# Attention stage: context accumulation shifted one chunk later with two alternating accumulator column ranges, and the context-row store moved into the next step

A Trainium2 kernel in raw Bass, reviewed for correctness before it was run.

## The reference

~~~python
import numpy as np
import jax
import jax.numpy as jnp
def _softmax(x, axis=-1):
    return jax.nn.softmax(x, axis=axis)
def _gelu(x):
    return jax.nn.gelu(x, approximate=True)
def _silu(x):
    return jax.nn.silu(x)
def _sigmoid(x):
    return jax.nn.sigmoid(x)
def _layernorm(x, axis=-1, eps=1e-05):
    m = jnp.mean(x, axis=axis, keepdims=True)
    v = jnp.var(x, axis=axis, keepdims=True)
    return (x - m) / jnp.sqrt(v + eps)
def _scatter_add(tgt, idx, src, axis=0):
    return tgt.at[idx].add(src)
def _segment_sum(src, seg, n):
    return jax.ops.segment_sum(src, seg, n)
kernel_name = 'mk_adj_seq_d1_adj_r2_db3cd1'
def setup_inputs(seed: int=0):
    np.random.seed(seed)
    _w = jnp.asarray
    def _rec_inputs():
        import jax
        import jax.numpy as jnp
        _gk = jax.random.key(seed)
        x = -0.0005207 + 1.001 * jax.random.normal(jax.random.fold_in(_gk, 1), (4096, 256), jnp.float32)
        _a = jax.random.bernoulli(jax.random.fold_in(_gk, 2), 0.00195312, (4096, 4096))
        adj = _a.astype(jnp.int32)
        return (x, adj)
    x, adj = _rec_inputs()
    def _L0_gnn_setup():
        import jax, jax.numpy as jnp
        import numpy as np
        D_MODEL = 256
        N_HEADS = 8
        D_K = D_MODEL // N_HEADS
        D_FF = 1024
        N = 2048
        EPS = 1e-05
        def _layer_norm(x, g, b):
            mu = jnp.mean(x, axis=-1, keepdims=True)
            var = jnp.mean(jnp.square(x - mu), axis=-1, keepdims=True)
            return (x - mu) * jax.lax.rsqrt(var + EPS) * g + b
        key = jax.random.key(seed)
        ks = jax.random.split(key, 16)
        s = 1.0 / np.sqrt(D_MODEL)
        sf = 1.0 / np.sqrt(D_FF)
        inp = {'h': jax.random.normal(ks[0], (N, D_MODEL), dtype=jnp.float32), 'adj': jax.random.randint(ks[1], (N, N), 0, 2, dtype=jnp.int32), 'Wq': jax.random.uniform(ks[2], (D_MODEL, D_MODEL), jnp.float32, -s, s), 'bq': jnp.zeros((D_MODEL,), jnp.float32), 'Wk': jax.random.uniform(ks[3], (D_MODEL, D_MODEL), jnp.float32, -s, s), 'bk': jnp.zeros((D_MODEL,), jnp.float32), 'Wv': jax.random.uniform(ks[4], (D_MODEL, D_MODEL), jnp.float32, -s, s), 'bv': jnp.zeros((D_MODEL,), jnp.float32), 'Wo': jax.random.uniform(ks[5], (D_MODEL, D_MODEL), jnp.float32, -s, s), 'bo': jnp.zeros((D_MODEL,), jnp.float32), 'W1': jax.random.uniform(ks[6], (D_FF, D_MODEL), jnp.float32, -s, s), 'b1': jnp.zeros((D_FF,), jnp.float32), 'W2': jax.random.uniform(ks[7], (D_MODEL, D_FF), jnp.float32, -sf, sf), 'b2': jnp.zeros((D_MODEL,), jnp.float32), 'ln1_g': jnp.ones((D_MODEL,), jnp.float32), 'ln1_b': jnp.zeros((D_MODEL,), jnp.float32), 'ln2_g': jnp.ones((D_MODEL,), jnp.float32), 'ln2_b': jnp.zeros((D_MODEL,), jnp.float32)}
        return inp
    _L0_gnn_all = _L0_gnn_setup()
    _L0_gnn_in = {k: v for k, v in _L0_gnn_all.items() if k in ('Wq', 'bq', 'Wk', 'bk', 'Wv', 'bv', 'Wo', 'bo', 'W1', 'b1', 'W2', 'b2', 'ln1_g', 'ln1_b', 'ln2_g', 'ln2_b')}
    del _L0_gnn_all
    return {'x': x, 'adj': adj, 'L0_gnn_Wq': _L0_gnn_in['Wq'], 'L0_gnn_bq': _L0_gnn_in['bq'], 'L0_gnn_Wk': _L0_gnn_in['Wk'], 'L0_gnn_bk': _L0_gnn_in['bk'], 'L0_gnn_Wv': _L0_gnn_in['Wv'], 'L0_gnn_bv': _L0_gnn_in['bv'], 'L0_gnn_Wo': _L0_gnn_in['Wo'], 'L0_gnn_bo': _L0_gnn_in['bo'], 'L0_gnn_W1': _L0_gnn_in['W1'], 'L0_gnn_b1': _L0_gnn_in['b1'], 'L0_gnn_W2': _L0_gnn_in['W2'], 'L0_gnn_b2': _L0_gnn_in['b2'], 'L0_gnn_ln1_g': _L0_gnn_in['ln1_g'], 'L0_gnn_ln1_b': _L0_gnn_in['ln1_b'], 'L0_gnn_ln2_g': _L0_gnn_in['ln2_g'], 'L0_gnn_ln2_b': _L0_gnn_in['ln2_b']}
def reference(x, adj, L0_gnn_Wq, L0_gnn_bq, L0_gnn_Wk, L0_gnn_bk, L0_gnn_Wv, L0_gnn_bv, L0_gnn_Wo, L0_gnn_bo, L0_gnn_W1, L0_gnn_b1, L0_gnn_W2, L0_gnn_b2, L0_gnn_ln1_g, L0_gnn_ln1_b, L0_gnn_ln2_g, L0_gnn_ln2_b):
    import jax
    import jax.numpy as jnp
    def _L0_gnn_ref(h, adj, Wq, bq, Wk, bk, Wv, bv, Wo, bo, W1, b1, W2, b2, ln1_g, ln1_b, ln2_g, ln2_b):
        import jax, jax.numpy as jnp
        import numpy as np
        D_MODEL = 256
        N_HEADS = 8
        D_K = D_MODEL // N_HEADS
        D_FF = 1024
        N = 2048
        EPS = 1e-05
        def _layer_norm(x, g, b):
            mu = jnp.mean(x, axis=-1, keepdims=True)
            var = jnp.mean(jnp.square(x - mu), axis=-1, keepdims=True)
            return (x - mu) * jax.lax.rsqrt(var + EPS) * g + b
        n = h.shape[0]
        mask = adj.astype(jnp.float32) + jnp.eye(n, dtype=jnp.float32)
        q = (h @ Wq.T + bq).reshape(n, N_HEADS, D_K)
        k = (h @ Wk.T + bk).reshape(n, N_HEADS, D_K)
        v = (h @ Wv.T + bv).reshape(n, N_HEADS, D_K)
        scores = jnp.einsum('nhd,mhd->hnm', q, k) / jnp.sqrt(jnp.float32(D_K))
        scores = jnp.where(mask[None, :, :] == 0, jnp.float32(-1000000000.0), scores)
        attn = jax.nn.softmax(scores, axis=-1)
        ctx = jnp.einsum('hnm,mhd->nhd', attn, v).reshape(n, D_MODEL)
        attn_out = ctx @ Wo.T + bo
        h1 = _layer_norm(h + attn_out, ln1_g, ln1_b)
        ff = jax.nn.relu(h1 @ W1.T + b1) @ W2.T + b2
        h2 = _layer_norm(h1 + ff, ln2_g, ln2_b)
        return h2
    x = _L0_gnn_ref(x, adj, L0_gnn_Wq, L0_gnn_bq, L0_gnn_Wk, L0_gnn_bk, L0_gnn_Wv, L0_gnn_bv, L0_gnn_Wo, L0_gnn_bo, L0_gnn_W1, L0_gnn_b1, L0_gnn_W2, L0_gnn_b2, L0_gnn_ln1_g, L0_gnn_ln1_b, L0_gnn_ln2_g, L0_gnn_ln2_b)
    return x
_drawn_inputs = setup_inputs
def setup_inputs(seed=0):
    import zlib
    import numpy as np
    out = dict(_drawn_inputs(seed))
    spreads = {'L0_gnn_bq': (0.0, 0.8),
     'L0_gnn_bk': (0.0, 0.8),
     'L0_gnn_bv': (0.0, 0.1),
     'L0_gnn_bo': (0.0, 0.1),
     'L0_gnn_b1': (0.0, 0.1),
     'L0_gnn_b2': (0.0, 0.1),
     'L0_gnn_ln1_g': (1.0, 0.2),
     'L0_gnn_ln1_b': (0.0, 0.1),
     'L0_gnn_ln2_g': (1.0, 0.2),
     'L0_gnn_ln2_b': (0.0, 0.1)}
    factors = {}
    for name, (base, spread) in spreads.items():
        noise = np.random.default_rng([zlib.crc32(name.encode()), seed]).standard_normal(out[name].shape)
        drawn = base * np.exp(spread * noise) if base else spread * noise
        out[name] = jnp.asarray(drawn.astype(out[name].dtype))
    for name, factor in factors.items():
        out[name] = (out[name] * factor).astype(out[name].dtype)
    return out
~~~

## The kernel before

This version passed the check below.

Parts that the change does not touch are left out, as marked.

~~~python
import concourse.bass as bass
from concourse import mybir
from contextlib import ExitStack
def build_gnn_layer(nc, x, adj, Wq, bq, Wk, bk, Wv, bv, Wo, bo, W1, b1, W2, b2,
                    ln1_g, ln1_b, ln2_g, ln2_b, out):
    fp32, fp32r, bf16, i32 = (mybir.dt.float32, mybir.dt.float32r, mybir.dt.bfloat16, mybir.dt.int32)
    ALU, ACT, AX = mybir.AluOpType, mybir.ActivationFunctionType, mybir.AxisListType
    ds = bass.ds
    N, D = x.shape
    FF = W1.shape[0]
    P = 128
    BANK = 512
    HEADS, DK = 8, 32
    GROUP = P // DK
    GROUPS = HEADS // GROUP
    HALVES = 4
    KB = D // P
    FB = FF // P
    TILES = N // P
    SUB = BANK // P
    BLOCKS = N // BANK
    SCALE = float(DK) ** -0.5
    MASKED = -1.0e9 / SCALE
    LOWEST = -3.0e38
    EPS = 1e-5
    k_halves = nc.dram_tensor("k_halves", (HALVES, D, N), fp32, kind="Internal").ap()
    q_halves = nc.dram_tensor("q_halves", (HALVES, D, N), fp32, kind="Internal").ap()
    ctx_dram = nc.dram_tensor("ctx_rows", (N, D), fp32, kind="Internal").ap()
# ... lines 29 to 35 left out
    def allocators(stack):
        def sb(name, shape, dt=fp32):
            return stack.enter_context(nc.sbuf_tensor(name, shape, dt))
        def bank(name):
            return stack.enter_context(nc.psum_tensor(name, [P, BANK], fp32))
        def sem(name):
            return stack.enter_context(nc.semaphore(name))
# ... lines 43 to 46 left out
    with whole:
# ... lines 48 to 50 left out
        with ExitStack() as stage:
# ... lines 52 to 80 left out
            PAIRS = BLOCKS // 2
            STORES = 4 * HALVES
# ... lines 83 to 86 left out
            def wait_reused(eng, semaphore, value):
                if not isinstance(value, int) or value > 0:
                    eng.wait_ge(semaphore, value)
            block = stage.enter_context(nc.Block())
# ... lines 91 to 98 left out
            def _(sp):
# ... lines 100 to 107 left out
                def pair(i):
                    first = isinstance(i, int)
                    for par in range(2):
                        wait_reused(sp, x_turned, 4 * i + 2 * par - 2 if not first else 0)
                        sp.dma_start(x_rows[par][:, :, :], token_block(x, 2 * i + par)).then_inc(x_in[par], 16)
                    for par in range(2):
                        cols = ds((2 * i + par) * BANK, BANK)
                        for o in range(4):
# ... lines 116 to 122 left out
                            elif o == 0:
                                wait_then_add(sp, high_ready, high_next, 1)
                            else:
                                sp.wait_ge(high_ready, high_next)
                            for r in high_at:
                                sp.dma_start(dst[r, rows, cols],
                                             high[par][o][:, :].bitcast(fp32)).then_inc(halves_stored[par], 16)
                            if first:
                                sp.wait_ge(low_ready, n + 1)
                            else:
                                if o > 0:
                                    sp.reg_alu(high_next, high_next, 1, ALU.add)
                                sp.wait_ge(low_ready, low_next)
                            for r in low_at:
                                sp.dma_start(dst[r, rows, cols],
                                             low[par][o][:, :].bitcast(fp32)).then_inc(halves_stored[par], 16)
                            if not first:
                                sp.reg_alu(low_next, low_next, 1, ALU.add)
                pair(0)
# ... lines 142 to 188 left out
            @block.scalar
            def _(act):
                for w in range(3):
                    act.wait_ge(w_turned, w + 1)
                    nc.scalar.activation(w_cols[w][:, :, :].rearrange("p c n -> p (c n)"), w_ps[w % 2][:, :],
                                         ACT.Copy).then_inc(w_copied, 1)
                act.wait_ge(bias_in, 64)
                def pair(i):
                    for par in range(2):
                        wait_reused(act, v_done, 4 * i + 2 * par - 2)
                        for c in range(KB):
                            act.wait_ge(x_turned, 4 * i + 2 * par + c + 1)
                            nc.scalar.activation(x_cols[par][:, c, :], x_ps[c][:, :], ACT.Copy).then_inc(x_copied, 1)
                        wait_reused(act, halves_stored[par], 16 * STORES * i)
                        for o in range(4):
                            bias = (bias_k, bias_q)[o // KB]
                            act.wait_ge(qk_done, 8 * i + 4 * par + o + 1)
                            nc.scalar.activation(high[par][o][:, :], qk_ps[o % 2][:, :], ACT.Identity,
                                                 bias=bias[:, o % KB:o % KB + 1]).then_inc(high_ready, 1)
                pairwise(act, pair)
            @block.vector
            def _(dve):
# ... lines 211 to 228 left out
        with ExitStack() as stage:
            sb, bank, sem = allocators(stage)
            CHUNKS = N // BANK
            CONV = 1024
            CONVS = N // CONV
            SCORES, TURNS = 2, 4
            UNITS = TILES * HEADS
            STEPS = 8
            k_stack = [sb(f"k_stack{h}", [P, N], fp32r) for h in range(GROUP)]
            q_stack = [sb(f"q_stack{i}", [P, GROUP, P], fp32r) for i in range(2)]
            exps = [sb(f"exps{i}", [P, N]) for i in range(4)]
            mask = [sb(f"mask{i}", [P, N], bf16) for i in range(2)]
# ... lines 241 to 244 left out
            turned_sb = [sb(f"turned_sb{i}", [P, BANK]) for i in range(4)]
            part_max = sb("part_max", [P, 2, CHUNKS])
            row_max = sb("row_max", [P, 2])
            neg_max = sb("neg_max", [P, 4])
            half_sums = sb("half_sums", [P, 4, 2])
            row_sum = sb("row_sum", [P, 4])
            inv_sum = sb("inv_sum", [P, 4])
            fold = sb("fold", [P, DK])
            ctx_cols = sb("ctx_cols", [P, P])
            ctx_rows = [sb(f"ctx_rows{i}", [P, P]) for i in range(2)]
            score_ps = [bank(f"score_ps{i}") for i in range(SCORES)]
            turn_ps = [bank(f"turn_ps{i}") for i in range(TURNS)]
            ctx_ps = bank("ctx_ps")
            fold_ps = bank("fold_ps")
            k_in = [sem(f"k_in{h}") for h in range(GROUP)]
            q_in = [sem(f"q_in{i}") for i in range(2)]
            adj_in = [sem(f"adj_in{i}") for i in range(2)]
            diag_in = sem("diag_in")
            adj_used = sem("adj_used")
            diag_step = sem("diag_step")
            mask_ready = sem("mask_ready")
            scored = sem("scored")
            masked = sem("masked")
            max_found = sem("max_found")
            max_ready = sem("max_ready")
            exped = sem("exped")
            turned = sem("turned")
            act_copied = sem("act_copied")
            dve_copied = sem("dve_copied")
            weighed = sem("weighed")
            ctx_copied = sem("ctx_copied")
            folded = sem("folded")
            sum_found = sem("sum_found")
            inv_ready = sem("inv_ready")
            normed = sem("normed")
            ctx_stored = [sem(f"ctx_stored{i}") for i in range(2)]
            fold_made = sem("fold_made")
            DVE_GROUPS = (0, 4)
            ACT_GROUPS = tuple(c for c in range(CHUNKS) if c not in DVE_GROUPS)
            def wait_copied(eng, unit, c):
                if c in DVE_GROUPS:
                    eng.wait_ge(dve_copied, len(DVE_GROUPS) * unit + DVE_GROUPS.index(c) + 1)
                else:
                    eng.wait_ge(act_copied, len(ACT_GROUPS) * unit + ACT_GROUPS.index(c) + 1)
            def every_step(eng, step, ahead_of_loop=None):
                for u in range(2):
                    step(u, u, u)
                half = UNITS // GROUPS
                for g in range(GROUPS):
                    first = 2 if g == 0 else g * half + 2
                    for u in range(first, first + STEPS - 2 if g == 0 else first + 6):
                        step(u, u % STEPS, u)
                    start = g * half + STEPS
                    if ahead_of_loop:
                        ahead_of_loop(start)
                    with eng.Fori(0, (half - STEPS) // STEPS) as i:
                        for j in range(STEPS):
                            step(start + STEPS * i + j, j, None)
                    if g < GROUPS - 1:
                        for u in range((g + 1) * half, (g + 1) * half + 2):
                            step(u, u % STEPS, u)
                for u in range(UNITS, UNITS + 4):
                    step(u, u % STEPS, u)
            def has(u, lag):
                return not isinstance(u, int) or 0 <= u - lag < UNITS
            def group_of(n, lag):
                return 0 if n - lag < UNITS // GROUPS else 1
            block = stage.enter_context(nc.Block())
            @block.sync
            def _(sp):
                def load_k(g):
                    for h in range(GROUP):
                        if g:
                            sp.wait_ge(scored, CHUNKS * (g * UNITS // GROUPS - GROUP + h + 1))
                        rows = ds((g * GROUP + h) * DK, DK)
                        for r in range(HALVES):
                            sp.dma_start(k_stack[h][r * DK:(r + 1) * DK, :].bitcast(fp32), k_halves[r, rows, :]).then_inc(k_in[h], 16)
                adj_used_next = expected(sp)
                def load_tile(g, tg, par, first):
                    t = g * TILES + tg
                    if not first:
                        sp.wait_ge(scored, CHUNKS * GROUP * (t - 1))
                    for r in range(HALVES):
                        src = q_halves[r, g * P:(g + 1) * P, ds(tg * P, P)].rearrange("(h d) n -> d h n", d=DK)
                        sp.dma_start(q_stack[par][r * DK:(r + 1) * DK, :, :].bitcast(fp32), src).then_inc(q_in[par], 16)
                    if not (first and par == 0):
                        sp.wait_ge(mask_ready, t)
                    sp.dma_start(adj_diag[:, :], adj[ds(tg * P, P), ds(tg * P, P)]).then_inc(diag_in, 16)
                    for c in range(CONVS):
                        if not isinstance(t, int):
                            wait_then_add(sp, adj_used, adj_used_next, 1)
                        elif t > 0 or c >= 2:
                            sp.wait_ge(adj_used, CONVS * t + c - 1)
                        sp.dma_start(adj_part[c % 2][:, :],
# ... lines 339 to 351 left out
            def _(pool):
                added_next, ready_next, masked_next = expected(pool), expected(pool), expected(pool)
                adj_in_next = [expected(pool) for _ in range(2)]
                def convert_tile(g, tg, par, first):
                    t = g * TILES + tg
                    looped = not isinstance(t, int)
                    pool.wait_ge(diag_in, 16 * t + 16)
                    pool.wait_ge(diag_step, 3 * t + 1)
                    nc.gpsimd.tensor_tensor(adj_diag[:, :], adj_diag[:, :], ident_i[:, :],
                                            ALU.add).then_inc(diag_step, 1)
                    if looped:
                        wait_then_add(pool, mask_ready, ready_next, 1)
                        wait_then_add(pool, diag_step, added_next, 3)
                    else:
                        pool.wait_ge(diag_step, 3 * t + 2)
                        if t > 0:
# ... lines 368 to 370 left out
                    for c in range(CONVS):
                        if looped:
                            wait_then_add(pool, adj_in[c % 2], adj_in_next[c % 2], 16)
                            wait_then_add(pool, masked, masked_next,
                                          CHUNKS // CONVS if c < CONVS - 1
                                          else CHUNKS * GROUP - (CONVS - 1) * CHUNKS // CONVS)
                        else:
                            pool.wait_ge(adj_in[c % 2], 16 * (CONVS // 2) * t + 16 * (c // 2) + 16)
                            if t >= 2:
                                pool.wait_ge(masked, last_use(t) + (c + 1) * CHUNKS // CONVS)
                        nc.gpsimd.tensor_scalar(mask[par][:, c * CONV:(c + 1) * CONV], adj_part[c % 2][:, :],
                                                0.0, MASKED, ALU.is_equal, ALU.mult).then_inc(adj_used, 1)
# ... lines 383 to 387 left out
                def last_use(t):
                    return CHUNKS * (GROUP * (t - 1) - 1)
                for g in range(GROUPS):
                    for par in range(2):
# ... lines 392 to 394 left out
                    pool.reg_mov(added_next, 3 * t + 2)
                    pool.reg_mov(masked_next, last_use(t) + CHUNKS // CONVS)
                    for k in range(2):
                        pool.reg_mov(adj_in_next[k], 16 * (CONVS // 2) * t + 16)
                    with pool.Fori(1, TILES // 2) as i:
                        for par in range(2):
                            convert_tile(g, 2 * i + par, par, False)
            @block.tensor
            def _(pe):
                def step(u, m, n):
                    h = m % GROUP
                    par = m // GROUP
                    for c in range(CHUNKS):
                        if has(u, 0):
                            if c == 0 and h == 0:
                                pe.wait_ge(q_in[par], 8 * (u - m) + 16 * HALVES)
                            if c == 0 and n is not None and n % (UNITS // GROUPS) < GROUP:
                                pe.wait_ge(k_in[h], 16 * HALVES * (group_of(n, 0) + 1))
                            if n is None or n > 0 or c >= SCORES:
                                pe.wait_ge(masked, CHUNKS * u + c - SCORES + 1)
                            nc.tensor.matmul(score_ps[c % SCORES][:, :], q_stack[par][:, h, :],
                                             k_stack[h][:, c * BANK:(c + 1) * BANK],
                                             start=True, stop=True).then_inc(scored, 1)
                        if has(u, 2):
                            v = u - 2
                            if c % (CHUNKS // 2) == 0:
                                pe.wait_ge(exped, 2 * v + c // (CHUNKS // 2) + 1)
                            if c >= TURNS:
                                wait_copied(pe, v, c - TURNS)
                            elif n is None or n > 2:
                                wait_copied(pe, v - 1, c + CHUNKS - TURNS)
                            for j in range(SUB):
                                kt = c * SUB + j
                                last = nc.tensor.transpose(turn_ps[c % TURNS][:, j * P:(j + 1) * P],
                                                           exps[(m - 2) % 4][:, kt * P:(kt + 1) * P], ident[:, :])
                            last.then_inc(turned, 1)
                        lag, gr = (2, c - 2) if c >= 2 else (3, c + CHUNKS - 2)
                        if has(u, lag):
                            v = u - lag
                            wait_copied(pe, v, gr)
                            if gr == 0:
                                if n is None or n > 2:
                                    pe.wait_ge(ctx_copied, v)
                            head = (m - lag) % GROUP
                            for j in range(SUB):
                                kt = gr * SUB + j
                                last = nc.tensor.matmul(
                                    ctx_ps[j * DK:(j + 1) * DK, 0:P],
                                    v_heads(n, lag, kt, head),
                                    turned_sb[gr % 4][:, j * P:(j + 1) * P],
                                    start=(gr == 0), stop=(gr == CHUNKS - 1), tile_position=(0, j * DK))
                            last.then_inc(weighed, 1)
                        if c == 4 and has(u, 3):
                            v = u - 3
                            pe.wait_ge(ctx_copied, v + 1)
                            if n is None or n > 3:
                                pe.wait_ge(normed, v)
                            nc.tensor.matmul(fold_ps[:, 0:DK], ctx_cols[:, :], fold[:, :],
                                             start=True, stop=True).then_inc(folded, 1)
                loop_group = [0]
                def v_heads(n, lag, kt, head):
                    g = group_of(n, lag) if n is not None else loop_group[0]
                    f = (g * GROUP + head) * DK
                    return v_sb[:, kt, f:f + DK]
                def counted(u, m, n):
                    if n is not None:
                        loop_group[0] = group_of(n, 0)
                    step(u, m, n)
                pe.wait_ge(fold_made, GROUP)
                every_step(pe, counted)
            @block.scalar
            def _(act):
                def step(u, m, n):
                    for half in range(2):
                        if has(u, 1):
                            v, b = u - 1, (m - 1) % 4
                            if half == 0:
                                act.wait_ge(max_ready, v + 1)
                            cols = slice(half * N // 2, (half + 1) * N // 2)
                            nc.scalar.activation(exps[b][:, cols], exps[b][:, cols], ACT.Exp,
                                                 bias=neg_max[:, b:b + 1], scale=SCALE,
                                                 accum_out=half_sums[:, b, half:half + 1]).then_inc(exped, 1)
                        if has(u, 2):
                            v = u - 2
                            for c in ACT_GROUPS:
                                if c // (CHUNKS // 2) != half:
                                    continue
                                act.wait_ge(turned, CHUNKS * v + c + 1)
                                if n is None or n > 2 or c >= 4:
                                    act.wait_ge(weighed, CHUNKS * v + c - 3)
                                nc.scalar.activation(turned_sb[c % 4][:, :], turn_ps[c % TURNS][:, :],
                                                     ACT.Copy).then_inc(act_copied, 1)
                    if m % GROUP == 3 and (n is None or n >= 7):
                        act.wait_ge(normed, u - 3)
                        par = ((m - 7) % STEPS) // GROUP
                        store(u - 7, n, par)
                def store(v, n, par):
                    g = group_of(n, 7) if n is not None else loop_group[0]
                    row = (v - g * (UNITS // GROUPS)) * (P // GROUP)
                    act.dma_start(ctx_dram[ds(row, P), g * P:(g + 1) * P],
                                  ctx_rows[par][:, :]).then_inc(ctx_stored[par], 16)
                loop_group = [0]
                def counted(u, m, n):
                    if n is not None:
                        loop_group[0] = group_of(n, 0)
                    step(u, m, n)
                every_step(act, counted)
                for par in range(2):
                    act.wait_ge(ctx_stored[par], 16 * TILES * GROUPS // 2)
            @block.vector
            def _(dve):
                nc.vector.tensor_copy(ident_i[:, :], ident[:, :]).then_inc(diag_step, 1)
                for j in range(GROUP):
                    nc.vector.tensor_copy(fold[j * DK:(j + 1) * DK, :],
                                          ident[j * DK:(j + 1) * DK, j * DK:(j + 1) * DK]).then_inc(fold_made, 1)
                scored_next = expected(dve)
                def step(u, m, n):
                    h, par = m % GROUP, m // GROUP
                    for c in range(CHUNKS):
                        if has(u, 0):
                            if c == 0:
                                if h == 0:
                                    dve.wait_ge(mask_ready, tile_count(u - m, par))
                                if n is None or n >= 4:
                                    dve.wait_ge(turned, CHUNKS * (u - 3))
                            if n is None:
                                wait_then_add(dve, scored, scored_next, 1)
                            else:
                                dve.wait_ge(scored, CHUNKS * u + c + 1)
                            cols = slice(c * BANK, (c + 1) * BANK)
                            nc.vector.tensor_tensor_reduce(
                                out=exps[m % 4][:, cols], in0=score_ps[c % SCORES][:, :], in1=mask[par][:, cols],
                                scale=1.0, scalar=LOWEST, op0=ALU.add, op1=ALU.max,
                                accum_out=part_max[:, m % 2, c:c + 1]).then_inc(masked, 1)
                        if c in DVE_GROUPS and has(u, 2):
                            v = u - 2
                            dve.wait_ge(turned, CHUNKS * v + c + 1)
                            if n is None or n > 2 or c >= 4:
                                dve.wait_ge(weighed, CHUNKS * v + c - 3)
                            nc.vector.tensor_copy(turned_sb[c % 4][:, :], turn_ps[c % TURNS][:, :]).then_inc(dve_copied, 1)
                        if c == 1 and has(u, 2):
                            v, b = u - 2, (m - 2) % 4
                            dve.wait_ge(exped, 2 * v + 2)
                            nc.vector.tensor_tensor(row_sum[:, b:b + 1], half_sums[:, b, 0:1],
                                                    half_sums[:, b, 1:2], ALU.add).then_inc(sum_found, 1)
                        if c == 3 and has(u, 2):
                            v, b = u - 2, (m - 2) % 4
                            dve.wait_ge(sum_found, v + 1)
                            nc.vector.reciprocal(inv_sum[:, b:b + 1], row_sum[:, b:b + 1]).then_inc(inv_ready, 1)
                        if c == 2 and has(u, 3):
                            v = u - 3
                            dve.wait_ge(weighed, CHUNKS * (v + 1))
                            if n is None or n > 3:
                                dve.wait_ge(folded, v)
                            nc.vector.tensor_copy(ctx_cols[:, :], ctx_ps[:, 0:P]).then_inc(ctx_copied, 1)
                        if c == 6 and has(u, 3):
                            v, b = u - 3, (m - 3) % 4
                            tile_par = ((m - 3) % STEPS) // GROUP
                            dve.wait_ge(folded, v + 1)
                            dve.wait_ge(inv_ready, v + 1)
                            if b == 0 and (n is None or n > 8):
                                dve.wait_ge(ctx_stored[tile_par], 2 * (v - (m - 3) % STEPS))
                            nc.vector.tensor_scalar(ctx_rows[tile_par][:, b * DK:(b + 1) * DK], fold_ps[:, 0:DK],
                                                    inv_sum[:, b:b + 1], None, ALU.mult).then_inc(normed, 1)
                    if has(u, 0):
                        dve.wait_ge(masked, CHUNKS * u + CHUNKS)
                        nc.vector.reduce_max(row_max[:, m % 2:m % 2 + 1], part_max[:, m % 2, :],
                                             AX.X).then_inc(max_found, 1)
                        dve.wait_ge(max_found, u + 1)
                        nc.vector.tensor_scalar(neg_max[:, m % 4:m % 4 + 1], row_max[:, m % 2:m % 2 + 1], -SCALE,
                                                None, ALU.mult).then_inc(max_ready, 1)
                def tile_count(first, par):
                    if isinstance(first, int):
                        return first // GROUP + par + 1
                    return tiles_before[0] + par + 1
                tiles_before = [0]
                def counted(u, m, n):
                    if n is None:
                        tiles_before[0] = (u - m) // GROUP
                    step(u, m, n)
                every_step(dve, counted, lambda start: dve.reg_mov(scored_next, CHUNKS * start + 1))
        with ExitStack() as stage:
            sb, bank, sem = allocators(stage)
            wo_rows = sb("wo_rows", [P, KB, D])
            w1_rows = sb("w1_rows", [P, FB, D])
            w2_rows = sb("w2_rows", [P, KB, FF])
            wo_cols = sb("wo_cols", [P, KB, D])
            w1_cols = sb("w1_cols", [P, KB, FF])
# ... lines 583 to 624 left out
            PAIRS = BLOCKS // 2
            block = stage.enter_context(nc.Block())
            @block.sync
            def _(sp):
# ... lines 629 to 635 left out
                def load(b, par, first):
                    if not first:
                        sp.wait_ge(wo_read, 2 * b - 2)
                    sp.dma_start(ctx_in_sb[par][:, :, :], token_block(ctx_dram, b)).then_inc(ctx_in[par], 16)
                    sp.dma_start(x_in_sb[par][:, :, :], token_block(x, b)).then_inc(xr_in[par], 16)
                def store(b, par):
                    sp.wait_ge(final_ready, b + 1)
                    sp.dma_start(token_block(out, b), final[par][:, :, :]).then_inc(out_stored[par], 16)
                for par in range(2):
                    load(par, par, True)
                with sp.Fori(0, PAIRS - 1) as i:
                    for par in range(2):
                        load(2 * i + 2 + par, par, False)
                        store(2 * i + par, par)
                for par in range(2):
                    store(BLOCKS - 2 + par, par)
                for par in range(2):
                    sp.wait_ge(out_stored[par], 16 * PAIRS)
            NORM = 2 + 16
            def ln1_before(b):
                return NORM * (2 * b - 1)
            def ln2_before(b, last_block):
                return NORM * (2 * b + (1 if last_block else 2))
            def blockwise(eng, step):
                for b in range(3):
# ... lines 661 to 666 left out
            def _(pe):
# ... lines 668 to 688 left out
                def project(b, par, first):
                    pe.wait_ge(ctx_in[par], 8 * (b - par) + 16)
                    for c in range(KB):
                        if not first:
                            pe.wait_ge(c_copied, 4 * b)
                        for s in range(SUB):
# ... lines 695 to 698 left out
                    for k in range(2):
                        if not first:
                            pe.wait_ge(wo_read, 2 * b)
                        for s in range(2):
# ... lines 703 to 714 left out
                def up(b, par, first):
                    pe.wait_ge(c_copied, 4 * b + 4)
                    for m in range(FB):
                        if not (first and m < 2):
                            pe.wait_ge(up_read, FB * b + m - 1)
                        for c in range(KB):
# ... lines 721 to 723 left out
                def down(b, first):
                    pe.wait_ge(up_read, FB * b + FB)
                    for k in range(2):
                        if not first:
                            pe.wait_ge(down_read, 2 * b)
                        for s in range(2):
# ... lines 730 to 736 left out
                def step(b, par, first, last):
                    if not last:
                        project(b + 1, 1 - par, False)
                    up(b, par, first)
                    down(b, first)
                    if not last:
                        turn_h1(b + 1, 1 - par)
                blockwise(pe, step)
            @block.scalar
            def _(act):
                n = 0
                for cols, nf in ((wo_cols, KB), (w1_cols, FB)):
                    for f0 in range(0, nf, 2):
                        act.wait_ge(wt_turned, n + 1)
                        nc.scalar.activation(cols[:, :, f0 * P:(f0 + 2) * P],
                                             turn_ps[n % 2][:, :].rearrange("p (c n) -> p c n", c=KB),
                                             ACT.Copy).then_inc(wt_copied, 1)
                        n += 1
                for m0 in range(0, FB, 2):
                    act.wait_ge(wt_turned, n + 1)
                    nc.scalar.activation(w2_cols[:, m0:m0 + 2, :],
                                         turn_ps[n % 2][:, :].rearrange("p (m n) -> p m n", m=2),
                                         ACT.Copy).then_inc(wt_copied, 1)
                    n += 1
                act.wait_ge(rows_in, 16 * (len(row_names) + 1))
                def ctx_copy(b, first):
                    for c in range(KB):
                        act.wait_ge(c_turned, 4 * b + c + 1)
                        if not first:
                            act.wait_ge(wo_done, 2 * b)
                        nc.scalar.activation(ctx_t[:, c, :], turn_ps[c][:, :], ACT.Copy).then_inc(c_copied, 1)
                def h1_copy(b, par, early):
                    for c in range(KB):
                        act.wait_ge(c_turned, 4 * b + c + 3)
                        if not early:
                            act.wait_ge(up_done, FB * (b - 1))
                        nc.scalar.activation(h1_t[par][:, c, :], turn_ps[c][:, :], ACT.Copy).then_inc(c_copied, 1)
                def root(w, before):
                    act.wait_ge(ln_step, before + 11)
                    nc.scalar.activation(std[w][:, :], var_eps[w][:, :], ACT.Sqrt).then_inc(std_ready, 1)
                ctx_copy(0, True)
                root(0, 0)
                h1_copy(0, 0, True)
                def step(b, par, first, last):
                    if not last:
                        ctx_copy(b + 1, False)
                    for m in range(FB):
                        if m == 2 and not first:
                            root(1, ln2_before(b - 1, False))
                        act.wait_ge(up_done, FB * b + m + 1)
                        if not first:
                            act.wait_ge(down_done, 2 * b)
                        nc.scalar.activation(hidden[:, m, :], up_ps[m % 2][:, :], ACT.Relu,
                                             bias=b1_cols[:, m:m + 1]).then_inc(up_read, 1)
                    if not last:
                        root(0, ln1_before(b + 1))
                        h1_copy(b + 1, 1 - par, first)
                blockwise(act, step)
                root(1, ln2_before(BLOCKS - 1, True))
            @block.vector
            def _(dve):
                def norm(w, done, which, gain, shift, to, end):
# ... lines 799 to 804 left out
                    dve.wait_ge(ln_step, done + 8)
                    nc.vector.tensor_scalar(var_eps[w][:, :], mean_var[w][:, :, 1], EPS, None,
                                            ALU.add).then_inc(ln_step, 1)
                    dve.wait_ge(std_ready, which + 1)
# ... lines 809 to 834 left out
                def ln1(b, par, early):
                    done = 0 if early else ln1_before(b)
                    dve.wait_ge(xr_in[par], 8 * (b - par) + 16)
                    for k in range(2):
# ... lines 839 to 848 left out
                    dve.wait_ge(wo_read, 2 * b + 2)
                    norm(0, done + 2, 0 if early else 2 * b - 1, "g1", "s1", h1[par], h1_ready)
                def ln2(b, par, early, last_block):
                    done = ln2_before(b, last_block)
# ... lines 853 to 864 left out
                    dve.wait_ge(down_read, 2 * b + 2)
                    if not early:
                        dve.wait_ge(out_stored[par], 8 * (b - par))
                    norm(1, done + 2, 2 * b + (1 if last_block else 2), "g2", "s2", final[par], final_ready)
                dve.wait_ge(rows_in, 16 * (len(row_names) + 1))
                ln1(0, 0, True)
                def step(b, par, first, last):
                    if not first:
                        ln2(b - 1, 1 - par, isinstance(b, int) and b < 3, False)
                    if not last:
                        ln1(b + 1, 1 - par, False)
                blockwise(dve, step)
                ln2(BLOCKS - 1, 1, False, True)
_INS = ["x", "adj", "L0_gnn_Wq", "L0_gnn_bq", "L0_gnn_Wk", "L0_gnn_bk", "L0_gnn_Wv", "L0_gnn_bv", "L0_gnn_Wo",
        "L0_gnn_bo", "L0_gnn_W1", "L0_gnn_b1", "L0_gnn_W2", "L0_gnn_b2", "L0_gnn_ln1_g", "L0_gnn_ln1_b",
        "L0_gnn_ln2_g", "L0_gnn_ln2_b"]
def kernel(**inputs):
# ... lines 882 to 887 left out
    for name in _INS:
        a = _np.ascontiguousarray(inputs[name])
        arrays[f"in_{name}"] = a
        args.append(nc.dram_tensor(f"in_{name}", a.shape, _mybir.dt.from_np(a.dtype), kind="ExternalInput").ap())
    out = nc.dram_tensor("out_h2", inputs["x"].shape, _mybir.dt.float32, kind="ExternalOutput").ap()
# ... lines 893 to 896 left out
~~~

## The change

The change loosens the attention pipeline by letting the context matmuls trail the transposes by three chunks instead of two, through a `BEHIND` constant. Consecutive units accumulate into alternate 128-column sides of `ctx_ps`, so the tensor engine can start a unit without waiting for the previous unit's evacuation. The fold and normalise steps move later to match. The store of finished context rows goes to the first half of a later scalar-engine step, with one extra drain step at the end, so the scalar engine does not stall on it.

~~~diff
--- before.py
+++ after.py
@@ -278,8 +278,9 @@
             inv_ready = sem("inv_ready")
             normed = sem("normed")
             ctx_stored = [sem(f"ctx_stored{i}") for i in range(2)]
             fold_made = sem("fold_made")
+            BEHIND = 3
             DVE_GROUPS = (0, 4)
             ACT_GROUPS = tuple(c for c in range(CHUNKS) if c not in DVE_GROUPS)
             def wait_copied(eng, unit, c):
                 if c in DVE_GROUPS:
@@ -302,9 +303,9 @@
                             step(start + STEPS * i + j, j, None)
                     if g < GROUPS - 1:
                         for u in range((g + 1) * half, (g + 1) * half + 2):
                             step(u, u % STEPS, u)
-                for u in range(UNITS, UNITS + 4):
+                for u in range(UNITS, UNITS + 5):
                     step(u, u % STEPS, u)
             def has(u, lag):
                 return not isinstance(u, int) or 0 <= u - lag < UNITS
             def group_of(n, lag):
@@ -427,25 +428,25 @@
                                 kt = c * SUB + j
                                 last = nc.tensor.transpose(turn_ps[c % TURNS][:, j * P:(j + 1) * P],
                                                            exps[(m - 2) % 4][:, kt * P:(kt + 1) * P], ident[:, :])
                             last.then_inc(turned, 1)
-                        lag, gr = (2, c - 2) if c >= 2 else (3, c + CHUNKS - 2)
+                        lag, gr = (2, c - BEHIND) if c >= BEHIND else (3, c + CHUNKS - BEHIND)
                         if has(u, lag):
                             v = u - lag
                             wait_copied(pe, v, gr)
                             if gr == 0:
-                                if n is None or n > 2:
-                                    pe.wait_ge(ctx_copied, v)
-                            head = (m - lag) % GROUP
+                                if n is None or n > 3:
+                                    pe.wait_ge(ctx_copied, v - 1)
+                            head, side = (m - lag) % GROUP, (m - lag) % 2
                             for j in range(SUB):
                                 kt = gr * SUB + j
                                 last = nc.tensor.matmul(
-                                    ctx_ps[j * DK:(j + 1) * DK, 0:P],
+                                    ctx_ps[j * DK:(j + 1) * DK, side * P:(side + 1) * P],
                                     v_heads(n, lag, kt, head),
                                     turned_sb[gr % 4][:, j * P:(j + 1) * P],
                                     start=(gr == 0), stop=(gr == CHUNKS - 1), tile_position=(0, j * DK))
                             last.then_inc(weighed, 1)
-                        if c == 4 and has(u, 3):
+                        if c == BEHIND + 2 and has(u, 3):
                             v = u - 3
                             pe.wait_ge(ctx_copied, v + 1)
                             if n is None or n > 3:
                                 pe.wait_ge(normed, v)
@@ -483,14 +484,13 @@
                                 if n is None or n > 2 or c >= 4:
                                     act.wait_ge(weighed, CHUNKS * v + c - 3)
                                 nc.scalar.activation(turned_sb[c % 4][:, :], turn_ps[c % TURNS][:, :],
                                                      ACT.Copy).then_inc(act_copied, 1)
-                    if m % GROUP == 3 and (n is None or n >= 7):
-                        act.wait_ge(normed, u - 3)
-                        par = ((m - 7) % STEPS) // GROUP
-                        store(u - 7, n, par)
+                        if half == 0 and m % GROUP == 0 and (n is None or n >= 8):
+                            act.wait_ge(normed, u - 4)
+                            store(u - 8, n, (m % STEPS) // GROUP)
                 def store(v, n, par):
-                    g = group_of(n, 7) if n is not None else loop_group[0]
+                    g = group_of(n, 8) if n is not None else loop_group[0]
                     row = (v - g * (UNITS // GROUPS)) * (P // GROUP)
                     act.dma_start(ctx_dram[ds(row, P), g * P:(g + 1) * P],
                                   ctx_rows[par][:, :]).then_inc(ctx_stored[par], 16)
                 loop_group = [0]
@@ -540,15 +540,15 @@
                         if c == 3 and has(u, 2):
                             v, b = u - 2, (m - 2) % 4
                             dve.wait_ge(sum_found, v + 1)
                             nc.vector.reciprocal(inv_sum[:, b:b + 1], row_sum[:, b:b + 1]).then_inc(inv_ready, 1)
-                        if c == 2 and has(u, 3):
-                            v = u - 3
+                        if c == BEHIND and has(u, 3):
+                            v, side = u - 3, (m - 3) % 2
                             dve.wait_ge(weighed, CHUNKS * (v + 1))
                             if n is None or n > 3:
                                 dve.wait_ge(folded, v)
-                            nc.vector.tensor_copy(ctx_cols[:, :], ctx_ps[:, 0:P]).then_inc(ctx_copied, 1)
-                        if c == 6 and has(u, 3):
+                            nc.vector.tensor_copy(ctx_cols[:, :], ctx_ps[:, side * P:(side + 1) * P]).then_inc(ctx_copied, 1)
+                        if c == BEHIND + 4 and has(u, 3):
                             v, b = u - 3, (m - 3) % 4
                             tile_par = ((m - 3) % STEPS) // GROUP
                             dve.wait_ge(folded, v + 1)
                             dve.wait_ge(inv_ready, v + 1)
~~~

## The check

The check is the build for the chip, then a run in the instruction-level simulator with its race detector on. The run must end, and the outputs must be finite and agree with the reference within bounds. The ways it can end:

A. it passes
B. a data race: two accesses to the same memory (SBUF, PSUM or DRAM) that nothing orders, a PSUM bank conflict among them
C. a semaphore race: a wait that different increments can meet, or an increment or clear that is not ordered with a wait and can change what the wait sees
D. deadlock or hang: instructions wait on each other for ever, whether the build finds the cycle, the simulator stops, or the run times out
E. NaN or inf turns up in an output or on the way
F. wrong values: finite, but they differ from the reference by more than the check allows
G. a read of memory that was never written or still holds another tile's data, or an access out of bounds
H. the build refuses the kernel: no space, an operand or instruction that the hardware rules do not allow, or a check of the builder such as low-precision accumulation
I. the chip stops the program with an error

## The review, before the run

Values used: N=4096, `CHUNKS`=8, `UNITS`=256, `GROUP`=4, `TURNS`=4, `STEPS`=8. At step u, PE weighs unit u-3 groups 5..7 at c=0..2, then unit u-2 groups 0..4 at c=3..7.

**`ctx_ps`, written by PE and read by DVE.** This is the riskiest place. The two sides are columns 0..127 and 128..255 of one `[P, BANK]` tensor, so they share one 2 KiB bank and all four quadrants.

Same-side reuse is ordered. Unit v waits `pe.wait_ge(ctx_copied, v - 1)`, so unit v-2 has been copied out. At n=2 and n=3 there is no earlier user, and the guard `n > 3` matches that.

The other side is not ordered. The old `pe.wait_ge(ctx_copied, v)` kept PE out of the bank until unit v-1 had been evacuated, and that wait is gone.

Take step 3:
- DVE at c=3 waits `weighed >= 8` and copies unit 0 from columns 0..127.
- PE, having finished unit 0 at c=2, goes on at c=3 to unit 1 group 0, writing columns 128..255.
- PE's waits there are `scored`/`masked` bookkeeping, `wait_copied(pe, 1, 0)` (a DVE copy made at c=0) and no `ctx_copied` wait.
- DVE's wait covers only unit 0's groups.

Neither instruction precedes the other. In steady state groups 0, 1 and 2 of unit v are all unordered with the copy of unit v-1. PE is first tied to that copy by the fold's `pe.wait_ge(ctx_copied, v + 1)` at c=5, which is issued after group 2.

The Trainium skill's PSUM page says that a TensorE write and a VectorE read in one bank and quadrant collide even at disjoint columns, and that guarding must be by bank and quadrant. Byte-disjoint sides do not help; a second bank would be needed. `score_ps` (2), `turn_ps` (4), `ctx_ps` and `fold_ps` already take eight banks.

**Accumulation bits.** `start=(gr == 0)` clears the bits of the whole bank in each quadrant. Unit v starts only after unit v-1's group 7 in PE order, so no open group is cut. The old data stays, and the values would be right.

**`turned_sb` and `turn_ps`.** The copies wait `weighed >= 8v + c - 3`, which is exactly the previous user of slot c%4. ACT chunks 1..3 of unit v need unit v-1 groups 5..7, weighed at PE c=0..2 of the same step. PE needs those copies only from c=4. DVE chunk 4 needs group 0, weighed at c=3. There is no cycle.

**Fold chain.** DVE copies at c=3, PE folds at c=5, DVE normalises at c=7. `ctx_cols` is guarded by `folded >= v`, and `fold_ps` by `normed >= v`. PE's c=6 and c=7 scores need masks from DVE c=4 and c=5, which do not depend on the c=7 normalise. No deadlock found.

**Stores.** They run at u=8,12,...,260: 30 in the first loop, two at 128 and 132, 30 in the second loop, two at 256 and 260. That makes 64, or 32 per parity, which meets the final wait of 512. `normed >= u - 4` covers units u-8..u-5. Parity `(m % STEPS) // GROUP` is right because the lag is 8. At u=260 the row is (252-128)*32 = 3968, which is in bounds.

**`ctx_rows` reuse.** DVE at v=8k waits `16k` on `ctx_stored`; ACT issued that store at step 8k, three steps earlier. For v=128 that is 256, or 16 stores. Two stores of one parity are never in flight together.

**Head, group and side indices.** `(m - lag) % 2` on PE and `(m - 3) % 2` on DVE both equal v mod 2. `group_of(n, 8)` gives group 0 at n=128 and 132. Inside the loops every lagged unit belongs to `loop_group[0]`.

**Drain step.** At u=259 and u=260 every `has` test fails, so only the last store runs. Shapes, dtypes and matmul tile positions stay legal, and no new uninitialised read appears.

The place that deserves the least trust is the relaxed `ctx_copied` wait with both sides in one bank.

A 15%, B 77%, C 1%, D 2%, E 1%, F 2%, G 1%, H 0.5%, I 0.5%.

Forecast: B

## The result

The version failed with a data race.

~~~text
PsumBankConflict: PSUM bank conflict (core 0): DVE READ(ctx_ps) and the earlier PE WRITE(ctx_ps) both use PSUM bank 6, partitions 0-31, and nothing orders them: the earlier instruction is PE instruction #322 and engine DVE is only synchronized with PE instructions through #308. Two engines may not access one 2048-byte PSUM bank within the same 32-partition quadrant at the same time, reads included and whether or not their bytes overlap (here partitions 0-31 on PE and 0-127 on DVE): the bank is one single-ported RAM per partition and the hardware does not arbitrate. On trn2 the NEFF runs to completion and NRT reports TRAINIUM_NC_ERROR_TYPE_PSUM_COLLISION (NRT_EXEC_COMPLETED_WITH_ERR, code 1004), a colliding read can return corrupted data and a colliding Activation or DVE write is mostly dropped; measured for every pairing of a PE write, an Activation read or write and a DVE read or write in one block, clean across quadrants and across banks. Order the two with a semaphore wait, or put them on different banks. (neuron-cc's scheduler fences such pairs, in a pass concourse does not run; Tile serializes the accesses to each PSUM bank.)
Prior Instruction I-1585 :  PE Matmult wait:S[act_copied]>=7 out=[dt.float32@ctx_ps_set+128:[[512, 32], [1, 128]]] in=[dt.float32@turned_sb1_set:[[512, 128], [1, 128]], dt.float32@v_sb_set+1056:[[8192, 128], [1, 32]]] start_tensor_calc=False stop_tensor_calc=False tile_size=(128, 32) tile_position=(0, 0) 
Current Instruction I-6502 : DVE TensorCopy wait:S[weighed]>=8 out=[dt.float32@ctx_cols_set:[[128, 128], [1, 128]]] in=[dt.float32@ctx_ps_set:[[512, 128], [1, 128]]]  update:S[ctx_copied]++1
~~~

## The repair

A later version passed the same check. Against the failing version:

~~~diff
--- before.py
+++ after.py
@@ -248,20 +248,19 @@
             neg_max = sb("neg_max", [P, 4])
             half_sums = sb("half_sums", [P, 4, 2])
             row_sum = sb("row_sum", [P, 4])
             inv_sum = sb("inv_sum", [P, 4])
             fold = sb("fold", [P, DK])
             ctx_cols = sb("ctx_cols", [P, P])
             ctx_rows = [sb(f"ctx_rows{i}", [P, P]) for i in range(2)]
             score_ps = [bank(f"score_ps{i}") for i in range(SCORES)]
             turn_ps = [bank(f"turn_ps{i}") for i in range(TURNS)]
-            ctx_ps = bank("ctx_ps")
-            fold_ps = bank("fold_ps")
+            ctx_ps = [bank(f"ctx_ps{i}") for i in range(2)]
             k_in = [sem(f"k_in{h}") for h in range(GROUP)]
             q_in = [sem(f"q_in{i}") for i in range(2)]
             adj_in = [sem(f"adj_in{i}") for i in range(2)]
             diag_in = sem("diag_in")
             adj_used = sem("adj_used")
             diag_step = sem("diag_step")
             mask_ready = sem("mask_ready")
             scored = sem("scored")
             masked = sem("masked")
@@ -429,34 +428,32 @@
                                 last = nc.tensor.transpose(turn_ps[c % TURNS][:, j * P:(j + 1) * P],
                                                            exps[(m - 2) % 4][:, kt * P:(kt + 1) * P], ident[:, :])
                             last.then_inc(turned, 1)
                         lag, gr = (2, c - BEHIND) if c >= BEHIND else (3, c + CHUNKS - BEHIND)
                         if has(u, lag):
                             v = u - lag
                             wait_copied(pe, v, gr)
                             if gr == 0:
                                 if n is None or n > 3:
-                                    pe.wait_ge(ctx_copied, v - 1)
+                                    pe.wait_ge(normed, v - 1)
                             head, side = (m - lag) % GROUP, (m - lag) % 2
                             for j in range(SUB):
                                 kt = gr * SUB + j
                                 last = nc.tensor.matmul(
-                                    ctx_ps[j * DK:(j + 1) * DK, side * P:(side + 1) * P],
+                                    ctx_ps[side][j * DK:(j + 1) * DK, 0:P],
                                     v_heads(n, lag, kt, head),
                                     turned_sb[gr % 4][:, j * P:(j + 1) * P],
                                     start=(gr == 0), stop=(gr == CHUNKS - 1), tile_position=(0, j * DK))
                             last.then_inc(weighed, 1)
                         if c == BEHIND + 2 and has(u, 3):
                             v = u - 3
                             pe.wait_ge(ctx_copied, v + 1)
-                            if n is None or n > 3:
-                                pe.wait_ge(normed, v)
-                            nc.tensor.matmul(fold_ps[:, 0:DK], ctx_cols[:, :], fold[:, :],
+                            nc.tensor.matmul(ctx_ps[(m - 3) % 2][:, P:P + DK], ctx_cols[:, :], fold[:, :],
                                              start=True, stop=True).then_inc(folded, 1)
                 loop_group = [0]
                 def v_heads(n, lag, kt, head):
                     g = group_of(n, lag) if n is not None else loop_group[0]
                     f = (g * GROUP + head) * DK
                     return v_sb[:, kt, f:f + DK]
                 def counted(u, m, n):
                     if n is not None:
                         loop_group[0] = group_of(n, 0)
@@ -540,27 +537,27 @@
                         if c == 3 and has(u, 2):
                             v, b = u - 2, (m - 2) % 4
                             dve.wait_ge(sum_found, v + 1)
                             nc.vector.reciprocal(inv_sum[:, b:b + 1], row_sum[:, b:b + 1]).then_inc(inv_ready, 1)
                         if c == BEHIND and has(u, 3):
                             v, side = u - 3, (m - 3) % 2
                             dve.wait_ge(weighed, CHUNKS * (v + 1))
                             if n is None or n > 3:
                                 dve.wait_ge(folded, v)
-                            nc.vector.tensor_copy(ctx_cols[:, :], ctx_ps[:, side * P:(side + 1) * P]).then_inc(ctx_copied, 1)
+                            nc.vector.tensor_copy(ctx_cols[:, :], ctx_ps[side][:, 0:P]).then_inc(ctx_copied, 1)
                         if c == BEHIND + 4 and has(u, 3):
                             v, b = u - 3, (m - 3) % 4
                             tile_par = ((m - 3) % STEPS) // GROUP
                             dve.wait_ge(folded, v + 1)
                             dve.wait_ge(inv_ready, v + 1)
                             if b == 0 and (n is None or n > 8):
                                 dve.wait_ge(ctx_stored[tile_par], 2 * (v - (m - 3) % STEPS))
-                            nc.vector.tensor_scalar(ctx_rows[tile_par][:, b * DK:(b + 1) * DK], fold_ps[:, 0:DK],
+                            nc.vector.tensor_scalar(ctx_rows[tile_par][:, b * DK:(b + 1) * DK], ctx_ps[(m - 3) % 2][:, P:P + DK],
                                                     inv_sum[:, b:b + 1], None, ALU.mult).then_inc(normed, 1)
                     if has(u, 0):
                         dve.wait_ge(masked, CHUNKS * u + CHUNKS)
                         nc.vector.reduce_max(row_max[:, m % 2:m % 2 + 1], part_max[:, m % 2, :],
                                              AX.X).then_inc(max_found, 1)
                         dve.wait_ge(max_found, u + 1)
                         nc.vector.tensor_scalar(neg_max[:, m % 4:m % 4 + 1], row_max[:, m % 2:m % 2 + 1], -SCALE,
                                                 None, ALU.mult).then_inc(max_ready, 1)
                 def tile_count(first, par):
~~~

## Which parts matter

Each of these was run through the same check:

- the repair without its part at lines 438 to 438 (from `pe.wait_ge(ctx_copied, v - 1)`) of the failing version: passed the check
- only the part of the repair at lines 443 to 443 (from `ctx_ps[j * DK:(j + 1) * DK, side * P:(side + 1) * P],`) of the failing version: was refused by the build ("IndexError: too many indices for AP: access pattern is 1-dimensional, but 2 were indexed /   line 465, in _: every_step(pe, counted) /   line 297, in every_step: step(u, u % STEPS, u)")
- only the part of the repair at lines 451 to 453 (from `if n is None or n > 3:`) of the failing version: was refused by the build ("IndexError: too many indices for AP: access pattern is 1-dimensional, but 2 were indexed /   line 463, in _: every_step(pe, counted) /   line 297, in every_step: step(u, u % STEPS, u)")
- only the part of the repair at lines 549 to 549 (from `nc.vector.tensor_copy(ctx_cols[:, :], ctx_ps[:, side * P:(side + 1) * `) of the failing version: was refused by the build ("IndexError: too many indices for AP: access pattern is 1-dimensional, but 2 were indexed /   line 575, in _: every_step(dve, counted, lambda start: dve.reg_mov(scored_next, CHUNKS * start + 1)) /   line 297, in every_step: step(u, u % STEPS, u)")
- only the part of the repair at lines 557 to 557 (from `nc.vector.tensor_scalar(ctx_rows[tile_par][:, b * DK:(b + 1) * DK], fo`) of the failing version: was refused by the build ("IndexError: too many indices for AP: access pattern is 1-dimensional, but 2 were indexed /   line 575, in _: every_step(dve, counted, lambda start: dve.reg_mov(scored_next, CHUNKS * start + 1)) /   line 297, in every_step: step(u, u % STEPS, u)")
- the repair without its part at lines 257 to 258 (from `ctx_ps = bank("ctx_ps")`) of the failing version: was refused by the build ("IndexError: too many indices for AP: access pattern is 1-dimensional, but 2 were indexed /   line 463, in _: every_step(pe, counted) /   line 297, in every_step: step(u, u % STEPS, u)")

## Why

**The fault.** Two lines of the change combine to make it. The context matmuls now write `ctx_ps[j * DK:(j + 1) * DK, side * P:(side + 1) * P]`. The wait at group 0 became `pe.wait_ge(ctx_copied, v - 1)` under `n > 3`, where it had been `ctx_copied, v` under `n > 2`. The two sides hold different bytes but lie in one `bank("ctx_ps")`. The old wait kept PE out of that bank until the previous unit had been copied out. The new wait protects only the same side, two units back.

**The two instructions named.** The DVE copy waits `weighed>=8`, which is `CHUNKS * (v + 1)` with v=0, so it is unit 0's copy in step 3 at c=3. The PE matmul waits `act_copied>=7`. `ACT_GROUPS` has six entries, so 6·1+0+1=7 is unit 1, group 1. The operands agree: `v_sb_set+1056` is kt=4 (4·256) plus head 1 (32), and `ctx_ps_set+128` is side 1. PE issues this matmul in step 3 at c=4.

**What orders them.** Nothing does.
- Before its copy, DVE has waited for unit 0's last weighing and, at the top of c=3, for `scored` to reach 8·3+3+1=28. The later of these on PE is the c=3 score matmul.
- After that matmul PE issues four transposes, four group-0 matmuls, one score matmul and four transposes, and then the named matmul. It is the fourteenth, which fits #308 to #322 if waits are not numbered separately.
- In the other direction, PE first waits for this copy at the fold, `pe.wait_ge(ctx_copied, v + 1)` at c=5, after group 2 of unit 1.

Groups 0 and 1, and group 2 as well, are therefore open against the copy. Why the tool named group 1 is not settled by the evidence.

**The repair.** `ctx_ps` becomes two banks, and every use picks `ctx_ps[side]` or `ctx_ps[(m - 3) % 2]`. Unit v+1 now writes a different bank from the one DVE is reading. This cures the conflict and does not merely quiet the checker. All eight banks were taken, so `fold_ps` is given up and the fold result moves to columns 128..159 of the unit's own bank.

That is safe in order: the fold waits until the unit has been copied, and the normalise waits for `folded`.

**The changed wait at line 438.** `normed, v - 1` was not needed, because the repair without it passed. The code shows why. Group 0 also does `wait_copied(pe, v, 0)`, which is a DVE copy at c=0 of step v+2. In DVE order it follows unit v-2's normalise at c=7 of step v+1. The same ordering covers the dropped `normed` wait before the fold; that removal was not run on its own.

**What the other part runs say.** They were refused with an `IndexError`, because a list index met a single tensor. They show that the lines which index `ctx_ps` as a list need the two-bank allocation, and nothing about the race.

The moved store, the extra drain step and the later fold and normalise positions do not cause the conflict, and the repair leaves them alone.

A smaller repair would keep one bank and restore `pe.wait_ge(ctx_copied, v)` under `n > 2`. It would cost the overlap between units. Not run.

## On a chip

Yes, when the two accesses overlap in time. The PSUM page of the Trainium skill reports `PSUM_COLLISION` (status 1004) for a TensorE write with a VectorE read in one bank and quadrant, disjoint columns included, and mostly wrong data for the colliding read. Here that could corrupt `ctx_cols`; whether this kernel's timing makes the two overlap on a chip is not shown.

## The review in hindsight

The forecast was right. The deciding step was to put both sides in one 2 KiB bank and then look for a wait replacing the removed `ctx_copied, v`. It took step 3, unit 0's copy against unit 1's matmuls, which is the reported pair. Its list of open groups (0, 1 and 2) includes the named group 1.

Three statements were loose:
- "DVE's wait covers only unit 0's groups" leaves out the `scored` wait at the top of c=3. That wait carries DVE's knowledge of PE past unit 0's groups, although it still stops before unit 1's group 0. The claim needed that check.
- "`scored`/`masked` bookkeeping" lists `scored` among PE's waits, but PE increments it and, of the two, waits on `masked` alone. The list also leaves out the transposes' `wait_copied(pe, v - 1, c + CHUNKS - TURNS)`, which does not order the pair either.
- "a second bank would be needed" is too strong. The tool text also offers a semaphore wait. The review counted eight banks in use, and the repair found the room by folding into spare columns of the unit's own bank.

## What to carry to other kernels

When one PSUM accumulator is split into alternating column ranges so that a wait can be relaxed, check by bank and 32-partition quadrant: disjoint columns of one bank still conflict between engines. For each relaxed wait, list what the removed value also ordered, and look for another wait that still covers it in both directions. If all eight banks are taken and a small result is to share the bank of the data it comes from, check that its write follows the read of that data, that no accumulation group is open in that bank when its `start=True` matmul runs, and that the next user of the bank follows its own read.
